# A change to a kernel

A Trainium2 kernel in raw Bass. Each change is traced through the code before it is run; then its result is given, and at the end why.

## The inputs

From the reference program:

~~~python
kernel_name = 'mk_adj_resnorm_d2_adj_r2_09e47f'
~~~

The reference program's inputs, by name, type and shape:

~~~text
x: float32 [8192, 64]
adj: float32 [8192, 8192]
L0_gnn_t: float32 [1]
L1_gnn_W_gat: float32 [64, 64]
L1_gnn_a_gat: float32 [128, 1]
L1_gnn_w_ih_e: float32 [192, 128]
L1_gnn_w_hh_e: float32 [192, 64]
L1_gnn_b_ih_e: float32 [192]
L1_gnn_b_hh_e: float32 [192]
L1_gnn_w_ih_n: float32 [192, 64]
L1_gnn_w_hh_n: float32 [192, 64]
L1_gnn_b_ih_n: float32 [192]
L1_gnn_b_hh_n: float32 [192]
~~~

## The kernel

This version passes the check below. Parts that the changes do not touch are left out, as marked.

~~~python
from contextlib import ExitStack
import concourse.bass as bass
from concourse import mybir
P = 128
Q = 32
G = P // Q
BANK = 512
D = 64
EPS = 1e-5
ALPHA = 0.2
NEG_INF = -9000000000000000.0
F_CONST, B_CONST, R_CONST = 1.0, 0.1, 0.01
# ... lines 13 to 23 left out
    def __init__(self, eng, sem, base=0):
        self.eng, self.sem, self.base, self.n = eng, sem, base, 0
# ... lines 26 to 29 left out
def build_gnn(nc, x, adj, w_gat, a_gat, w_ih_e, w_hh_e, b_ih_e, b_hh_e, w_ih_n, w_hh_n, b_ih_n, b_hh_n, out):
    N = adj.shape[0]
    GQ = N // G
    C = GQ // Q
    NB = N // P
    assert N % 8192 == 0 and x.shape[1] == D
    STRIP = 4 * BANK
    SPT = N // STRIP
    RING = 8
    TPB = RING // SPT
    LNG = 8
    GROUPS = C // LNG
    GC = C // 2
    XG = C // 4
    K = N // BANK
    UC = 16
    SLOTS = 4
    HC = 4
    RH = BANK // Q // 2
    U = 2 * (C // UC)
    MS = 4
    H = 2 * U
    RB = BANK // Q
    scratch = nc.dram_tensor("h_rows", (N, D), F32, kind="Internal").ap()
    stack = ExitStack()
    def sem(name):
        return stack.enter_context(nc.semaphore(name))
    def keep(name, shape, dt):
        return stack.enter_context(nc.sbuf_tensor(name, shape, dt))
    with stack:
        hk = keep("hk", [P, C, D], F32)
        parts = keep("parts", [P, C, 2, D], F32R)
        ring = keep("ring", [P, RING, STRIP], F32)
# ... lines 63 to 65 left out
        ps = stack.enter_context(nc.psum_tensor("ps", [P, 8, BANK], F32))
# ... lines 67 to 92 left out
        nat = keep("nat", [P, 4, D], F32)
        stage = keep("stage", [P, 4, D], F32)
# ... lines 95 to 102 left out
        xn = final[:, :, :].rearrange("p a m -> p (a m)").rearrange("p (c d) -> p c d", d=D)
        x2 = mask[:, :, :, :].rearrange("p s c i -> p (s c i)")
        slot_view = [at[:, i, :, :].rearrange("p c i -> p (c i)") for i in range(4)]
        pair = parts[:, C - 4:C, :, :].rearrange("p c e d -> p (c e d)").rearrange("p (t e m) -> p t e m", t=2, e=2)
# ... lines 107 to 110 left out
        sq = slot_view[3][:, 0:LNG * D].rearrange("p (c d) -> p c d", d=D)
# ... lines 112 to 115 left out
        wsum = [final[:, 2, :], at[:, 2, 1, :]]
        y = final[:, 7, 0:4 * D].rearrange("p (b d) -> p b d", d=D)
        yo = final[:, 7, 4 * D:8 * D].rearrange("p (b d) -> p b d", d=D)
        prob = [prob0, at[:, 2, 2, 0:4 * D].rearrange("p (b d) -> p b d", d=D)]
        ysq = hn[:, 0:4 * D].rearrange("p (b d) -> p b d", d=D)
        cnt = [tr, tz]
# ... lines 122 to 129 stand in the diff
        s_dsign = sem("diagonal_signs")
        s_raw = {prefix: [sem(f"{prefix}unit_loaded{i}") for i in range(SLOTS)] for prefix in ("f_", "g_")}
        s_miss, s_missed, s_flag = sem("misses_by_row"), sem("misses"), sem("flag_made")
        b = dict(locals())
        one_pass(nc, b)
def one_pass(nc, b):
    flag = b["flag"]
    first = First(nc, b)
    fast = Fast(nc, b, first)
    full = Full(nc, b)
    with nc.Block() as block:
        @block.sync
# ... lines 142 to 157 left out
            nc.tensor.matmul(b["ps"][0:1, HN, 0:b["K"]], b["one"][:, :], b["seen_k"][:, :], start=True,
                             stop=True).then_inc(b["s_missed"], 1)
# ... lines 160 to 185 left out
def load_unit(eng, b, prefix, k, v, groups=(0, 1, 2, 3)):
    RH, UC, GQ, slot = b["RH"], b["UC"], b["GQ"], v % b["SLOTS"]
    wide, rows = v // 2, v % 2
    raw = unit_view(b, slot).rearrange("p (f m) -> p f m", f=RH)
    for g in groups:
        eng.dma_start(
            raw[Q * g:Q * g + Q, :, :],
            b["adj"][bass.ds(k * BANK + rows * (RH * Q), RH * Q),
                     GQ * g + UC * Q * wide:GQ * g + UC * Q * (wide + 1)].rearrange(
                "(f ii) m -> ii f m", ii=Q)).then_inc(b["s_raw"][prefix][slot], 16)
def freed(v):
    return 4 * (v // 2) + v % 2 - 5
def unit_view(b, slot):
    return b["ring"][:, 2 * slot:2 * slot + 2, :].rearrange("p r m -> p (r m)")
def pair_view(t, pair):
    at = 2 * (pair % 2)
# ... lines 202 to 217 stand in the diff
    dve.wait_ge(fast.s["mask_ready"], K * b["H"])
    dve.wait_ge(b["s_counts"], 4)
    nc.vector.tensor_reduce(b["seen_k"][:, :], b["seen"][:, :].rearrange("p (k h) -> p k h", k=K), AX,
                            ALU.add).then_inc(s_miss, 1)
    nc.vector.tensor_reduce(b["count_k"][:, :], b["count"][:, :].rearrange("p (k e) -> p k e", k=K), AX,
                            ALU.add).then_inc(s_miss, 1)
    dve.wait_ge(s_miss, 2)
    nc.vector.tensor_tensor(out=b["seen_k"][:, :], in0=b["seen_k"][:, :], in1=b["count_k"][:, :],
                            op=ALU.subtract).then_inc(s_miss, 1)
    dve.wait_ge(b["s_missed"], 1)
    nc.vector.tensor_scalar(b["miss"][:, 0:K], b["ps"][0:1, HN, 0:K], 0.0, None, ALU.not_equal).then_inc(s_miss, 1)
    dve.wait_ge(s_miss, 4)
    nc.vector.tensor_reduce(b["miss"][:, K:K + 1], b["miss"][:, 0:K], AX, ALU.max).then_inc(s_miss, 1)
    dve.wait_ge(s_miss, 5)
    nc.vector.tensor_copy(b["flag"][:, :], b["miss"][:, K:K + 1]).then_inc(b["s_flag"], 1)
    dve.wait_ge(b["s_flag"], 1)
class First:
# ... lines 235 to 241 left out
        self.s = {n: b["sem"](n) for n in self.SEMS.split()}
        self.s_x = [b["sem"](f"x_loaded{i}") for i in range(4)]
        self.s_strip = [b["sem"](f"strip_loaded{i}") for i in range(b["RING"])]
        self.UNITS = b["LNG"] * b["SPT"]
    def load_x(self, eng, part):
        b = self.b
        cs = slice(part * b["C"] // 4, (part + 1) * b["C"] // 4)
        eng.dma_start(b["xn"][:, cs, :], b["x"].rearrange("(c p) d -> p c d", p=P)[:, cs, :]).then_inc(self.s_x[part], 16)
    def sync(self, sp):
        nc, b, s = self.nc, self.b, self.s
        N, STRIP, SPT, RING, TPB, C, adj = (b[n] for n in "N STRIP SPT RING TPB C adj".split())
# ... lines 253 to 255 left out
            sp.dma_start(b["ring"][:, slot, :], adj[bass.ds(P * tile, P), STRIP * strip:STRIP * (strip + 1)]
                         ).then_inc(self.s_strip[slot], 16)
        for part in range(4):
            sp.wait_ge(self.s_x[part], 16)
        for slot in range(RING):
            load(slot // SPT, slot % SPT, slot)
        with nc.allow_non_contiguous_dma(reason="the diagonal, once"):
            sp.dma_start(b["dnat"][:, :], adj.rearrange("i j -> (i j)")[0:N * N:N + 1].rearrange(
                "(b p) -> p b", p=P)).then_inc(s["diagonal_loaded"], 16)
        with sp.Fori(1, C // TPB) as body:
            for slot in range(RING):
                sp.wait_ge(s["gram_free"], 2 + (body - 1) * RING + slot + 1)
                carry(sp, b["s_carry"])
                sp.wait_ge(s["signs_summed"], (body - 1) * RING + slot + 1)
                carry(sp, b["s_carry"])
                load(body * TPB + slot // SPT, slot % SPT, slot)
# ... lines 272 to 278 stand in the diff
        pool.dma_start(wstage[0:D, 0, :], b["w_gat"]).then_inc(s_w, 16)
        for dup in range(2):
            for m in range(2):
                pool.dma_start(wstage[0:D, 2 + 6 * m + dup:2 + 6 * m + 6:2, :],
                               b["w_ih_e"].rearrange(gate_view, t=3)[:, :, D * m:D * m + D]).then_inc(s_w, 16)
# ... lines 284 to 292 left out
    def gpsimd(self, pool):
        nc, b, s = self.nc, self.b, self.s
        ident, pick, two, power, keep_x, sq, lsum = (b[n] for n in "ident pick two power keep_x sq lsum".split())
        LNG, XG, GC, GROUPS = b["LNG"], b["XG"], b["GC"], b["GROUPS"]
# ... lines 297 to 313 left out
        for half in range(2):
# ... lines 315 to 320 left out
        with pool.Fori(0, GROUPS - 1) as grp:
# ... lines 322 to 330 left out
            chain.after(nc.gpsimd.tensor_tensor(out=hg, in0=sq, in1=lsum[:, 1, :].unsqueeze(2).to_broadcast(wide),
                                                op=ALU.subtract))
            carry(pool, b["s_carry"])
            nc.gpsimd.tensor_tensor(out=sq, in0=hg, in1=hg, op=ALU.mult).then_inc(s["squares_ready"], 1)
            pool.wait_ge(s["variance_ready"], grp + 1)
            chain.after(nc.gpsimd.tensor_tensor(out=lsum[:, 3, :], in0=lsum[:, 2, :], in1=power[:, 0:LNG],
                                                op=ALU.pow))
# ... lines 338 to 354 stand in the diff
        pool.wait_ge(b["s_dsign"], 1)
        pool.wait_ge(s["signs_counted"], b["GROUPS"])
        nc.gpsimd.tensor_tensor(out=count[:, :], in0=count[:, :], in1=b["dsign"][:, :],
                                op=ALU.subtract).then_inc(s_counts, 1)
        pool.wait_ge(s_counts, 1)
# ... lines 360 to 363 left out
    def scalar(self, act):
        nc, b, s, ps = self.nc, self.b, self.s, self.b["ps"]
        x2, pair, signs, ring, rowsign = (b[n] for n in "x2 pair signs ring rowsign".split())
        LNG, SPT, RING, GROUPS, XG = (b[n] for n in "LNG SPT RING GROUPS XG".split())
        for part in range(2, 4):
            self.load_x(act, part)
        for q in range(XG):
            act.wait_ge(s["xt_transposed"], q + 1)
            nc.scalar.copy(x2[:, BANK * q:BANK * (q + 1)], ps[:, q % 4, :]).then_inc(s["high_ready"], 1)
        def make_pair(tile):
# ... lines 374 to 376 left out
            lo, hi = slice(0, D), slice(D, P)
# ... lines 378 to 388 left out
        nc.scalar.copy(wie[:, :, :, :].rearrange("p m t d -> p (m t d)"), ps[:, 5, 0:6 * D]).then_inc(kept, 1)
        nc.scalar.copy(whh[:, :, :].rearrange("p t (e d) -> p (t e) d", e=2),
                       ps[0:D, 6, 0:6 * D].rearrange("p (t d) -> p t d", d=D)).then_inc(kept, 1)
        nc.scalar.copy(wihn[:, :, :], ps[0:D, 4, D:4 * D].rearrange("p (t d) -> p t d", d=D)).then_inc(kept, 1)
        act.wait_ge(s["weight_products"], 1)
        nc.scalar.copy(va[:, 0, :], ps[:, 7, 0:2]).then_inc(kept, 1)
        nc.scalar.copy(va[:, 1, 0:1], ps[:, 7, 1:2]).then_inc(kept, 1)
        nc.scalar.copy(va[:, 1, 1:2], ps[:, 7, 0:1]).then_inc(kept, 1)
        nc.scalar.copy(w2[D:P, :, :], ps[D:P, 7, D:4 * D].rearrange("p (t d) -> p t d", d=D)).then_inc(kept, 1)
        act.wait_ge(kept, 9)
        nc.scalar.copy(w_edge[0:D, :, :], wie[0:D, 0, 0:2, :]).then_inc(kept, 1)
        nc.scalar.copy(w_edge[D:P, :, :], whh[:, 0:2, 0:D]).then_inc(kept, 1)
        nc.scalar.copy(w_node[0:D, :, :], whh[:, 0:2, D:2 * D]).then_inc(kept, 1)
        nc.scalar.copy(w_node[D:P, :, :], w2[D:P, 0:2, :]).then_inc(kept, 1)
        row_signs = rowsign.rearrange("p c s -> p (c s)")
        for unit in range(GROUPS * self.UNITS):
            grp, i = divmod(unit, self.UNITS)
            act.wait_ge(self.s_strip[unit % RING], (unit // RING + 1) * 16)
            if unit >= 2:
                act.wait_ge(s["signs_summed"], unit - 1)
            nc.scalar.activation(signs[:, unit % 2, :], ring[:, unit % RING, :], ACT.Sign,
                                 accum_out=row_signs[:, unit:unit + 1]).then_inc(s["signs_summed"], 1)
            tile = unit // SPT + 1
# ... lines 412 to 428 stand in the diff
        XG, SPT, TPB, RING, STRIP, C = (b[n] for n in "XG SPT TPB RING STRIP C".split())
        pe.wait_ge(s["ident_made"], 2)
        for q in range(XG):
            if q % (XG // 4) == 0:
                pe.wait_ge(self.s_x[q // (XG // 4)], 16)
            if q >= 4:
                pe.wait_ge(s["low_ready"], q - 3)
            for i in range(4):
                for half in range(2):
                    last = nc.tensor.matmul(ps[D * half:D * half + D, q % 4, P * i:P * i + P],
                                            xn[:, 4 * q + i, :], ident[:], start=True, stop=True,
                                            skip_group_check=True)
            last.then_inc(s["xt_transposed"], 1)
# ... lines 442 to 449 left out
        for o in range(6):
            last = nc.tensor.transpose(ps[0:D, 6, D * o:D * o + D], wstage[0:D, 14 + o, :], id64)
# ... lines 452 to 458 left out
        with pe.Fori(0, C // TPB) as body:
            for t in range(TPB):
                pe.wait_ge(s["pair_ready"], (body * TPB + t) * 3 + 3)
                for strip in range(SPT):
# ... lines 463 to 466 left out
                    for e in range(2):
                        for i in range(4):
                            cols = slice(STRIP * strip + BANK * i, STRIP * strip + BANK * (i + 1))
                            last = nc.tensor.matmul(ps[:, 4 * (n % 2) + i, :], pair[:, t % 2, e, :], x2[:, cols],
                                                    start=e == 0, stop=e == 1)
                    last.then_inc(s["gram_ready"], 1)
    def vector(self, dve):
        nc, b, s, ps = self.nc, self.b, self.s, self.b["ps"]
        x2, ring, bias, brz, bhn = (b[n] for n in "x2 ring bias brz bhn".split())
        RING, GROUPS, XG, C = b["RING"], b["GROUPS"], b["XG"], b["C"]
        hi = slice(D, P)
        dve.sem_inc(s["gram_free"], 2)
# ... lines 479 to 492 left out
        AT = {1: self.shift, 5: self.mean, 9: self.variance}
        def group(grp, first):
            chain = None if first else Chain(dve, s["vector_chain"], (grp - 1) * 3)
            for i in range(self.UNITS):
                if not first and i in AT:
                    AT[i](dve, grp - 1, chain)
                unit = grp * self.UNITS + i
# ... lines 500 to 530 left out
    def variance(self, dve, grp, chain):
# ... lines 532 to 539 left out
    def last_mean(self, dve):
        nc, b, chain = self.nc, self.b, self.chain
        hg, wide = self.last_group()
        lsum, sq, grp = b["lsum"], b["sq"], b["GROUPS"] - 1
# ... lines 544 to 549 left out
    def last_variance(self, dve):
        nc, b, chain = self.nc, self.b, self.chain
        hg, wide = self.last_group()
        lsum, sq, grp = b["lsum"], b["sq"], b["GROUPS"] - 1
        chain.after(nc.vector.tensor_tensor(out=hg, in0=sq, in1=lsum[:, 1, :].unsqueeze(2).to_broadcast(wide),
                                            op=ALU.subtract))
        chain.after(nc.vector.tensor_tensor(out=sq, in0=hg, in1=hg, op=ALU.mult))
# ... lines 557 to 561 left out
    def last_rows(self, dve):
# ... lines 563 to 568 left out
    def second_low(self, dve):
        nc, b = self.nc, self.b
        for q in (2, 3):
            cs = slice(q * b["C"] // 4, (q + 1) * b["C"] // 4)
            dve.wait_ge(b["s_hi"][1], q - 1)
            nc.vector.tensor_tensor(out=b["parts"][:, cs, 1, :], in0=b["hk"][:, cs, :],
                                    in1=b["parts"][:, cs, 0, :].bitcast(F32), op=ALU.subtract).then_inc(b["s_lo"][1], 1)
def make_not_diag(nc, pool, b):
    shift = b["U"] // 2
    nc.gpsimd.memset(b["not_diag"][:], 1.0).then_inc(b["s_nd"], 1)
    for g in range(G):
        pool.wait_ge(b["s_nd"], g + 1)
        nd = b["not_diag"][Q * g:Q * g + Q, g * shift + shift - 1, :]
        nc.gpsimd.affine_select(out=nd, in_=nd, compare_op=ALU.not_equal, fill=0.0, base=0,
                                pattern=[[-1, Q]], channel_multiplier=1).then_inc(b["s_nd"], 1)
    pool.wait_ge(b["s_nd"], G + 1)
def no_diagonal(nc, pool, b, prefix, k, u):
    U, UC, RH, SLOTS = b["U"], b["UC"], b["RH"], b["SLOTS"]
    start = (u % 2) * RH * Q
    raw = unit_view(b, u % SLOTS)[:, start:start + Q]
    diag = bass.AP(tensor=raw.tensor, offset=raw.offset, ap=[list(raw.ap[0]), [UC * Q + Q, RH], [1, Q]])
    pool.wait_ge(b["s_raw"][prefix][u % SLOTS], (k * (U // SLOTS) + u // SLOTS + 1) * (16 * G))
    carry(pool, b["s_carry"])
    return nc.gpsimd.tensor_tensor(
        out=diag, in0=diag,
        in1=b["not_diag"][:, bass.ds(k + (U // 2 - 1 - u // 2), 1), :].to_broadcast([P, RH, Q]), op=ALU.mult)
ACC_T, ACC_S, ACC_C = 0, 1, 2
# ... lines 596 to 641 stand in the diff
        H, HC, RH = self.H, b["HC"], b["RH"]
        lo, hi = slice(0, D), slice(D, P)
        sums, wsum, lows, co, ls, y = b["sums"][0], b["wsum"][0], b["lows"], b["co"], b["ls"], b["y"]
        hT, tr, tz, hn, nn = b["hT"], b["tr"], b["tz"], b["hn"], b["nn"]
        wide = [P, 4, D]
        CHAIN = 19
        def of(table, k):
            return b[table][:, bass.ds(k * 4, 4)]
        def turn(k, half, first):
            n = k * H + half
            pair, rows = half // 2, half % 2
            v = 2 * (pair // 2) + rows
            if pair % 2 == 0:
                dve.wait_ge(s["diagonal_out"], k * self.U + v + 1)
            if not (first and half < 4):
                dve.wait_ge(s["weighed_done"], n - rows - 2)
                dve.wait_ge(s["mask_ready"], n - rows - 2)
            raw = unit_view(b, v % b["SLOTS"]).rearrange("p (f c q) -> p f c q", f=RH, q=Q)
            to = pair_view(b["at"], pair)[:, :, RH * Q * rows:RH * Q * (rows + 1)]
            nc.vector.transpose(
# ... lines 662 to 669 stand in the diff
            nc.vector.tensor_tensor(out=sums[lo, :], in0=ps[lo, ACC_S, :], in1=lows[lo, :],
                                    op=ALU.add).then_inc(s["summed"], 1)
        def softmax(k, c):
            a, top = co[:, 0, :, 0], co[:, 2, :, 0]
            dve.wait_ge(s["by_row_ready"], k + 1)
# ... lines 675 to 679 left out
            c.after(nc.vector.tensor_tensor(out=co[:, 3, :, 0], in0=a, in1=top, op=ALU.subtract))
            nc.vector.tensor_scalar(co[:, 3, :, 1], top, -1.0, NEG_INF, ALU.mult, ALU.add).then_inc(s["logits_ready"], 1)
        def probabilities(k, c):
# ... lines 683 to 691 left out
        def scale(k, c):
            dve.wait_ge(s["probabilities_spread"], k + 1)
            dve.wait_ge(s["weighed_summed"], k + 1)
            nc.vector.tensor_tensor(out=wsum[hi, :], in0=ps[hi, IN, :], in1=wsum[hi, :],
                                    op=ALU.mult).then_inc(s["scaled"], 1)
        def reset(k, c):
            dve.wait_ge(s["tanh_r_ready"], k + 1)
            dve.wait_ge(s["h_part_ready"], k + 1)
            dve.wait_ge(s["gates"], k * 3 + 2)
            c.after(nc.vector.scalar_tensor_tensor(out=hn, in0=tr, scalar=1.0, in1=hn, op0=ALU.add, op1=ALU.mult))
            nc.vector.tensor_tensor(out=hn, in0=ps[:, IN, :], in1=hn, op=ALU.add).then_inc(s["new_input_ready"], 1)
        def update(k, c):
            dve.wait_ge(s["new_ready"], k + 1)
            dve.wait_ge(s["ht_ready"], (k + 1) * 3)
            dve.wait_ge(s["tanh_z_ready"], k + 1)
            c.after(nc.vector.tensor_tensor(out=hT, in0=hT, in1=nn, op=ALU.subtract))
            c.after(nc.vector.scalar_tensor_tensor(out=tz, in0=tz, scalar=1.0, in1=hT, op0=ALU.add, op1=ALU.mult))
            nc.vector.scalar_tensor_tensor(out=hT, in0=tz, scalar=0.5, in1=nn, op0=ALU.mult,
                                           op1=ALU.add).then_inc(s["state_ready"], 1)
        def residual(k, c):
            dve.wait_ge(s["turned_back"], k + 1)
# ... lines 713 to 721 stand in the diff
            c.after(nc.vector.tensor_tensor(out=y, in0=y, in1=ls[:, 1, :].unsqueeze(2).to_broadcast(wide),
                                            op=ALU.subtract))
        def variance(k, c):
# ... lines 725 to 763 stand in the diff
            if not (first and half < MS):
                act.wait_ge(s["added_done"], n - half % 2 - 2)
            cols = slice(RH * Q * (half % 2), RH * Q * (half % 2 + 1))
            nc.scalar.activation(
                pair_view(b["mask"], half // 2)[:, :, cols], pair_view(b["at"], half // 2)[:, :, cols].bitcast(U32),
                ACT.Sign, accum_out=b["seen"][:, bass.ds(n, 1)]).then_inc(s["mask_ready"], 1)
# ... lines 770 to 787 stand in the diff
        def exps(k):
            act.wait_ge(s["logits_ready"], k + 1)
            nc.scalar.activation(b["co"][:, 4, :, 0:2], b["co"][:, 3, :, 0:2], ACT.Exp).then_inc(s["exps_ready"], 1)
        def state_in(k):
            act.wait_ge(s["ht_turned"], k + 1)
            nc.scalar.copy(b["hT"], ps[:, MISC, :]).then_inc(s["ht_ready"], 1)
            nc.scalar.copy(b["sums"][0][hi, :], ps[hi, MISC, :]).then_inc(s["ht_ready"], 1)
            nc.scalar.copy(b["wsum"][0][lo, :], ps[lo, MISC, :]).then_inc(s["ht_ready"], 1)
        def gates(k):
            act.wait_ge(s["gates"], k * 3 + 1)
            nc.scalar.activation(b["tr"], ps[:, R, :], ACT.Tanh, bias=b["brz"][:, 0:1],
                                 scale=0.5).then_inc(s["tanh_r_ready"], 1)
            nc.scalar.activation(b["hn"], ps[:, HN, :], ACT.Identity, bias=b["bhn"][:, 0:1],
                                 scale=0.5).then_inc(s["h_part_ready"], 1)
            act.wait_ge(s["gates"], k * 3 + 3)
            nc.scalar.activation(b["tz"], ps[:, Z, :], ACT.Tanh, bias=b["brz"][:, 1:2],
                                 scale=0.5).then_inc(s["tanh_z_ready"], 1)
        def new(k):
# ... lines 806 to 825 stand in the diff
        with act.Fori(1, self.K - 1) as k:
# ... lines 827 to 833 stand in the diff
        lo, hi = slice(0, D), slice(D, P)
        h, parts = b["hk"], b["parts"][:, :, :, :].rearrange("p c e d -> p c (e d)")
        sums, wsum = b["sums"][0], b["wsum"][0]
# ... lines 837 to 846 stand in the diff
                o = ps[D * (cl % 2):D * (cl % 2) + D, ACC_T, :]
                last = mm(o, h[:, c, :], b["at"][:, half % 4, cl, :], start=c < 2, stop=c >= H * HC - 2)
            last.then_inc(s["weighed_done"], 1)
        def add(k, half, first):
            if half == 0 and not first:
                pe.wait_ge(s["added_low_copied"], k)
                pe.wait_ge(s["summed"], k)
            if first and half in (0, H // 2):
                pe.wait_ge(b["s_lo"][half // (H // 2)], 1 + half // (H // 2))
            pe.wait_ge(s["mask_ready"], k * H + half - half % 2 + 2)
            for cl in range(HC):
                c = half * HC + cl
                last = mm(ps[:, ACC_S, :], parts[:, c, :], b["mask"][:, half % MS, cl, :], start=c == 0,
                          stop=c == H * HC - 1)
            last.then_inc(s["added_done"], 1)
        def turn_h(k):
            pe.wait_ge(s["staged_loaded"], (k + 1) * 16)
            pe.wait_ge(s["y_read"], k + 1)
            for i in range(4):
                for half in range(2):
                    last = mm(ps[D * half:D * half + D, MISC, P * i:P * i + P], b["stage"][:, i, :], b["ident"][:],
                              start=True, stop=True)
            last.then_inc(s["ht_turned"], 1)
        def small(k):
            pe.wait_ge(s["summed"], k + 1)
            for q in range(4):
                last = mm(ps[:, HN, q:q + 1], sums[lo, P * q:P * q + P], b["va"][lo, 0, 0:1], start=True, stop=True)
            last.then_inc(s["by_row_ready"], 1)
        def spread(k):
            pe.wait_ge(s["probabilities_ready"], k + 1)
            for q in range(4):
                last = mm(ps[hi, IN, P * q:P * q + P], b["prob"][0][:, q, :], b["ident"][:, :], start=True, stop=True)
            last.then_inc(s["probabilities_spread"], 1)
        def gates(k):
# ... lines 881 to 883 left out
            def r_or_z(t, bank):
                mm(ps[lo, bank, :], b["w_edge"][:, t, :], sums, start=True, stop=True)
                mm(ps[hi, bank, :], b["w_node"][:, t, :], wsum, start=True, stop=True,
                   skip_group_check=True).then_inc(s["gates"], 1)
            r_or_z(0, R)
            mm(ps[lo, IN, :], b["wie"][lo, 0, 2, :], sums[lo, :], start=True, stop=True)
            mm(ps[hi, IN, :], b["w2"][hi, 2, :], wsum[hi, :], start=True, stop=True,
               skip_group_check=True).then_inc(s["gates"], 1)
            r_or_z(1, Z)
        def back(k):
            pe.wait_ge(s["state_ready"], k + 1)
            for q in range(4):
# ... lines 896 to 906 stand in the diff
                    for half in (2 * pair, 2 * pair + 1):
                        add(k, half, first)
        block(0, True, None)
        with pe.Fori(1, self.K) as k:
            block(k, False, k - 1)
        block(None, False, self.K - 1)
class Full:
    SEMS = (
        "diagonal_out turned split_ready mask_ready weighed_done added_done weighed_low_copied "
        "added_low_copied count_copied added_copied weighed_copied summed by_row_ready "
        "probabilities_ready exps_ready logits_ready probabilities_spread scaled ht_turned ht_ready "
# ... lines 918 to 920 left out
    def __init__(self, nc, b):
        self.nc, self.b = nc, b
        self.s = {n: b["sem"]("g_" + n) for n in self.SEMS.split()}
        self.N, self.K, self.U, self.H = b["N"], b["K"], b["U"], b["H"]
# ... lines 925 to 930 left out
    def sync(self, sp):
        b, s, U = self.b, self.s, self.U
        slots = b["SLOTS"]
# ... lines 934 to 949 left out
    def vector(self, dve):
        nc, b, s, ps = self.nc, self.b, self.s, self.b["ps"]
        H, HC, RB, N = self.H, b["HC"], b["RB"], self.N
        hi = slice(D, P)
        CHAIN = 32
        def turn(k, half):
            n = k * H + half
            wide, part = half // 4, half % 4
            if part == 0:
                dve.wait_ge(s["diagonal_out"], k * self.U + 2 * wide + 2)
            raw = b["ring"][:, 4 * (wide % 2):4 * (wide % 2) + 4, :].rearrange("p r m -> p (r m)").rearrange(
                "p (f c q) -> p f c q", f=RB, q=Q)
            nc.vector.transpose(
                b["at"][:, 0, :, :].rearrange("p c (f q) -> p f c q", q=Q),
                raw[:, :, HC * part:HC * part + HC, :]).then_inc(s["turned"], 1)
            dve.wait_ge(s["turned"], n + 1)
            for i, sign in enumerate((1.0, -1.0)):
                m = n * 2 + i
                dve.wait_ge(s["added_done"], m + 1)
                dve.wait_ge(s["weighed_done"], m + 1)
                nc.vector.tensor_scalar(b["at"][:, 1, :, :], b["at"][:, 0, :, :], sign, 0.0,
                                        ALU.mult, ALU.max).then_inc(s["split_ready"], 1)
                nc.vector.tensor_scalar(b["mask"][:, 0, :, :], b["at"][:, 0, :, :], sign, 0.0,
                                        ALU.mult, ALU.is_gt).then_inc(s["mask_ready"], 1)
                dve.wait_ge(s["split_ready"], m + 1)
                dve.wait_ge(s["mask_ready"], m + 1)
        def evac(k, c):
            dve.wait_ge(s["added_done"], self.products_done(k))
            for i in range(2):
                wsum, sums = b["wsum"][i][hi, :], b["sums"][i][0:D, :]
                nc.vector.tensor_copy(wsum, ps[hi, 3 * i + ACC_T, :]).then_inc(s["weighed_copied"], 1)
# ... lines 981 to 983 left out
                c.after(nc.vector.tensor_tensor(out=wsum, in0=wsum, in1=b["lows"][hi, :], op=ALU.add))
                dve.wait_ge(s["added_copied"], k * 2 + i + 1)
                dve.wait_ge(s["added_low_copied"], k * 2 + i + 1)
                nc.vector.tensor_tensor(out=sums, in0=sums, in1=b["lows"][0:D, :], op=ALU.add).then_inc(s["summed"], 1)
        def softmax(k, c):
# ... lines 989 to 1012 left out
        def probabilities(k, c):
# ... lines 1014 to 1027 left out
        def scale(k, c):
# ... lines 1029 to 1033 left out
        def reset(k, c):
# ... lines 1035 to 1041 left out
        def update(k, c):
# ... lines 1043 to 1059 left out
            nc.vector.tensor_tensor(out=y, in0=y, in1=b["nat"][:, :, :],
                                    op=ALU.add).then_inc(s["rows_used"], 1)
# ... lines 1062 to 1068 left out
            nc.vector.tensor_scalar(ls[:, 2, :], ls[:, 0, :], 1.0 / D, EPS, ALU.mult, ALU.add).then_inc(s["variance_ready"], 1)
        def result(k, c):
            dve.wait_ge(s["rstd_ready"], k + 1)
            dve.wait_ge(s["stored"], k * 16 + 16)
            nc.vector.tensor_tensor(out=b["yo"], in0=b["y"],
                                    in1=b["ls"][:, 3, :].unsqueeze(2).to_broadcast([P, 4, D]),
                                    op=ALU.mult).then_inc(s["result_ready"], 1)
# ... lines 1076 to 1082 left out
        dve.sem_inc(s["y_read"], 1)
        dve.sem_inc(s["rows_used"], 1)
        dve.sem_inc(s["stored"], 16)
        self.each_block(dve, body)
    def scalar(self, act):
        nc, b, s, ps = self.nc, self.b, self.s, self.b["ps"]
        hi = slice(D, P)
        def chunk_rows(k):
            return b["scratch"][bass.ds(k * BANK, BANK), :].rearrange("(b p) d -> p b d", p=P)
        def body(k, first):
# ... lines 1093 to 1113 left out
            nc.scalar.activation(b["tr"], ps[:, R, :], ACT.Tanh, bias=b["brz"][:, 0:1],
                                 scale=0.5).then_inc(s["tanh_r_ready"], 1)
            nc.scalar.activation(b["hn"], ps[:, HN, :], ACT.Identity, bias=b["bhn"][:, 0:1],
                                 scale=0.5).then_inc(s["h_part_ready"], 1)
# ... lines 1118 to 1128 left out
    def tensor(self, pe):
        nc, b, s, ps = self.nc, self.b, self.s, self.b["ps"]
        H, HC = self.H, b["HC"]
        lo, hi = slice(0, D), slice(D, P)
        h, parts = b["hk"], b["parts"][:, :, :, :].rearrange("p c e d -> p c (e d)")
# ... lines 1134 to 1203 left out
        pe.sem_inc(s["weighed_done"], 1)
        pe.sem_inc(s["added_done"], 1)
# ... lines 1206 to 1223 left out
~~~

## The check

Each version is built for the chip and then run in the instruction-level simulator with its race detector on. The run must end, and the outputs must be finite and agree with the reference within bounds. A version can fail by a data race, a semaphore race, a deadlock, NaN or inf, wrong values, a read of memory that it has not written, or a refusal by the build. The simulator fills memory that was never written with NaN and refuses most reads of bytes that still belong to an earlier tile. The race detector takes semaphore waits and drains, with what follows from them, as order. Queue order serves between TensorE's matmuls and transposes, except in the row-tile case below; on another engine it does not order a compute instruction's write after an earlier compute instruction's read, whatever the distance. It also counts as data races, when nothing orders them, two engines on one PSUM bank and 32-partition quadrant, reads included; two matmuls from different row tiles of one tiling mode into one bank and quadrant; and two Pool instructions in which different Q7 cores both read or both write the same 16 partitions, the cores being counted from each operand's start partition. A wait on an engine's compute instruction covers its earlier compute instructions. Most reads of SBUF or PSUM bytes last written under another tensor's name are refused, padding included.

## Change 1, to the kernel above

~~~diff
--- before.py
+++ after.py
@@ -122,8 +122,8 @@
         lows = nn
         s_carry = sem("carries_waits")
         s_nd = sem("not_diag_made")
-        s_scr = sem("h_stored")
-        s_hk = [sem("h_back_even"), sem("h_back_odd")]
+        s_scr, s_scr_last = sem("h_stored"), sem("h_last_stored")
+        s_hk, s_hk_last = [sem("h_back_even"), sem("h_back_odd")], sem("h_last_back")
         s_hi = [sem("high_first_half"), sem("high_second_half")]
         s_lo = [sem("low_first_half"), sem("low_second_half")]
         s_counts = sem("counts_ready")
@@ -202,16 +202,19 @@
     return t[:, at:at + 2, :, :].rearrange("p s c i -> p (s c) i")
 def h_rows(b, grp):
     return b["scratch"][P * b["LNG"] * grp:P * b["LNG"] * (grp + 1), :]
-def store_rows(eng, b, s_ln, grp):
+def wait_half_back(eng, b, half):
+    eng.wait_ge(b["s_hk"][half], 16 * (G - half))
+    if half == 1:
+        eng.wait_ge(b["s_hk_last"], 16)
+def store_rows(eng, b, s_ln, grp, stored):
     LNG = b["LNG"]
     eng.wait_ge(s_ln, grp + 1)
     eng.dma_start(h_rows(b, grp).rearrange("(c p) d -> p c d", p=P),
-                  b["xn"][:, LNG * grp:LNG * (grp + 1), :]).then_inc(b["s_scr"], 16)
-def rows_back(eng, b, grp):
+                  b["xn"][:, LNG * grp:LNG * (grp + 1), :]).then_inc(stored, 16)
+def rows_back(eng, b, grp, back):
     g, half, GC = grp // 2, grp % 2, b["GC"]
-    eng.wait_ge(b["s_scr"], 16 * (grp + 1))
     eng.dma_start(b["hk"][Q * g:Q * g + Q, GC * half:GC * (half + 1), :],
-                  h_rows(b, grp).rearrange("(c q) d -> q c d", q=Q)).then_inc(b["s_hk"][half], 16)
+                  h_rows(b, grp).rearrange("(c q) d -> q c d", q=Q)).then_inc(back, 16)
 def compare(nc, dve, b, fast):
     K, s_miss = b["K"], b["s_miss"]
     assert BANK * b["N"] < 1 << 24
@@ -272,7 +275,7 @@
         for u in range(b["SLOTS"]):
             sp.wait_ge(s["gram_free"], 2 + C * SPT - RING + 2 * (u + 1))
             sp.wait_ge(s["signs_summed"], C * SPT - RING + 2 * (u + 1))
-            load_unit(sp, b, "f_", 0, u)
+            load_unit(sp, b, "f_", 0, u, (0, 1))
     def load_weights(self, pool):
         nc, b, s_w, wstage = self.nc, self.b, self.s["weights_loaded"], self.b["wstage"]
         gate_view = "(t n) k -> n t k"
@@ -338,17 +341,17 @@
             carry(pool, b["s_carry"])
             nc.gpsimd.tensor_tensor(out=hg, in0=hg, in1=lsum[:, 3, :].unsqueeze(2).to_broadcast(wide),
                                     op=ALU.mult).then_inc(s["ln_done"], 1)
-        hk, parts = b["hk"], b["parts"]
-        pool.wait_ge(b["s_hk"][0], 16 * G)
-        nc.gpsimd.tensor_copy(parts[:, 0:GC, 0, :], hk[:, 0:GC, :]).then_inc(b["s_hi"][0], 1)
-        pool.wait_ge(b["s_hi"][0], 1)
-        nc.gpsimd.tensor_tensor(out=parts[:, 0:GC, 1, :], in0=hk[:, 0:GC, :],
-                                in1=parts[:, 0:GC, 0, :].bitcast(F32), op=ALU.subtract).then_inc(b["s_lo"][0], 1)
     def last_power(self, pool):
         nc, b, s = self.nc, self.b, self.s
         pool.wait_ge(s["variance_ready"], b["GROUPS"])
         nc.gpsimd.tensor_tensor(out=b["lsum"][:, 3, :], in0=b["lsum"][:, 2, :], in1=b["power"][:, 0:b["LNG"]],
                                 op=ALU.pow).then_inc(s["rstd_ready"], 1)
+    def first_low(self, pool):
+        nc, b = self.nc, self.b
+        pool.wait_ge(b["s_hi"][0], 2)
+        nc.gpsimd.tensor_tensor(out=b["parts"][:, 0:b["GC"], 1, :], in0=b["hk"][:, 0:b["GC"], :],
+                                in1=b["parts"][:, 0:b["GC"], 0, :].bitcast(F32),
+                                op=ALU.subtract).then_inc(b["s_lo"][0], 1)
     def count_rows(self, pool):
         nc, b, s = self.nc, self.b, self.s
         count, some, off, zeros, s_counts = b["count"], b["some"], b["off"], b["zeros"], b["s_counts"]
@@ -412,17 +415,27 @@
             if unit % SPT == 1 and tile < GROUPS * LNG:
                 make_pair(tile)
             if grp and i == 14:
-                store_rows(act, b, s["ln_done"], grp - 1)
-            if grp and i == 20:
-                rows_back(act, b, grp - 1)
+                store_rows(act, b, s["ln_done"], grp - 1, b["s_scr"])
+            if grp and i == 24:
+                act.wait_ge(b["s_scr"], 16 * grp)
+                rows_back(act, b, grp - 1, b["s_hk"][(grp - 1) % 2])
+            done = unit - (GROUPS * self.UNITS - RING)
+            if done in (3, 5, 7):
+                self.first_unit(act, done // 2 - 1)
+        self.first_unit(act, b["SLOTS"] - 1)
         act.wait_ge(s["diagonal_loaded"], 16)
         nc.scalar.activation(b["dsign"][:, :], b["dnat"][:, :], ACT.Sign).then_inc(b["s_dsign"], 1)
-    def second_high(self, act):
+    def first_unit(self, act, u):
+        strips = self.UNITS * self.b["GROUPS"] - self.b["RING"] + 2 * (u + 1)
+        act.wait_ge(self.s["signs_summed"], strips)
+        act.wait_ge(self.s["gram_free"], 2 + strips)
+        load_unit(act, self.b, "f_", 0, u, (2, 3))
+    def high(self, act, half):
         nc, b = self.nc, self.b
-        act.wait_ge(b["s_hk"][1], 16 * G)
-        for q in (2, 3):
+        wait_half_back(act, b, half)
+        for q in (2 * half, 2 * half + 1):
             cs = slice(q * b["C"] // 4, (q + 1) * b["C"] // 4)
-            nc.scalar.copy(b["parts"][:, cs, 0, :], b["hk"][:, cs, :]).then_inc(b["s_hi"][1], 1)
+            nc.scalar.copy(b["parts"][:, cs, 0, :], b["hk"][:, cs, :]).then_inc(b["s_hi"][half], 1)
     def tensor(self, pe):
         nc, b, s, ps = self.nc, self.b, self.s, self.b["ps"]
         ident, xn, wstage, wT, x2, pair = (b[n] for n in "ident xn wstage wT x2 pair".split())
@@ -596,46 +609,65 @@
 R, Z, IN, HN, MISC = 3, 4, 5, 6, 7
 class Fast:
     SEMS = (
-        "diagonal_out turned mask_ready weighed_done added_done weighed_low_copied added_low_copied "
+        "diagonal_out turned mask_ready weighed_done added_done weighed_copied added_low_copied "
         "weighed_summed summed by_row_ready logits_ready exps_ready probabilities_ready "
         "probabilities_spread scaled ht_turned ht_ready gates tanh_r_ready tanh_z_ready h_part_ready "
-        "new_input_ready new_ready state_ready turned_back y_read rows_loaded rows_used variance_ready "
+        "new_input_ready new_ready state_ready turned_back y_read rows_used variance_ready "
         "rstd_ready result_ready stored staged_loaded chain")
     def __init__(self, nc, b, first):
         self.nc, self.b, self.first = nc, b, first
         self.s = {n: b["sem"]("f_" + n) for n in self.SEMS.split()}
         self.N, self.K, self.U, self.H = b["N"], b["K"], b["U"], b["H"]
     def sync(self, sp):
-        b, s, U = self.b, self.s, self.U
+        b, s, U, K = self.b, self.s, self.U, self.K
         slots = b["SLOTS"]
-        last = b["GROUPS"] - 1
-        for u in range(slots, U):
-            if u == slots:
-                store_rows(sp, b, self.first.s["ln_done"], last)
-            if u == slots + 1:
-                rows_back(sp, b, last)
-            sp.wait_ge(s["turned"], freed(u))
-            load_unit(sp, b, "f_", 0, u, (0, 1))
-        with sp.Fori(1, self.K) as k:
-            for u in range(U):
+        def store(k):
+            sp.wait_ge(s["result_ready"], k + 1)
+            sp.dma_start(b["out"][bass.ds(k * BANK, BANK), :].rearrange("(b p) d -> p b d", p=P),
+                         b["yo"]).then_inc(s["stored"], 16)
+        def block(k, first, old):
+            for u in range(slots if first else 0, U):
                 sp.wait_ge(s["turned"], k * (2 * U) + freed(u))
                 load_unit(sp, b, "f_", k, u, (0, 1))
+                if old is not None and u == slots:
+                    store(old)
+        block(0, True, None)
+        block(1, False, None)
+        with sp.Fori(2, K) as k:
+            block(k, False, k - 2)
+        store(K - 2)
+        store(K - 1)
+        sp.wait_ge(s["stored"], 16 * (K + 1))
     def gpsimd(self, pool):
         nc, b, s = self.nc, self.b, self.s
         def power(k):
             pool.wait_ge(s["variance_ready"], k + 1)
             nc.gpsimd.tensor_tensor(out=b["ls"][:, 3, :], in0=b["ls"][:, 2, :], in1=b["power"][:, 0:4],
                                     op=ALU.pow).then_inc(s["rstd_ready"], 1)
-        def block(k, first):
+        def rows(k):
+            pool.wait_ge(s["rows_used"], k + 1)
+            pool.dma_start(b["stage"][:, :, :], b["scratch"][bass.ds(k * BANK, BANK), :].rearrange(
+                "(b p) d -> p b d", p=P)).then_inc(s["staged_loaded"], 16)
+        def block(k, prev):
             for u in range(self.U):
                 no_diagonal(nc, pool, b, "f_", k, u).then_inc(s["diagonal_out"], 1)
-                if first and u == 1:
-                    self.first.last_power(pool)
-        block(0, True)
+                if prev is None and u == 0:
+                    self.first.first_low(pool)
+                if prev is None and u == 1:
+                    pool.wait_ge(b["s_scr_last"], 16)
+                    rows_back(pool, b, last, b["s_hk_last"])
+                if prev is not None and u == 0:
+                    rows(prev)
+        last = b["GROUPS"] - 1
+        self.first.last_power(pool)
+        store_rows(pool, b, self.first.s["ln_done"], last, b["s_scr_last"])
+        block(0, None)
         self.first.count_rows(pool)
+        pool.wait_ge(b["s_scr"], 16 * last)
         with pool.Fori(1, self.K) as k:
-            block(k, False)
+            block(k, k - 1)
             power(k - 1)
+        rows(self.K - 1)
         power(self.K - 1)
     def vector(self, dve):
         nc, b, s, ps = self.nc, self.b, self.s, self.b["ps"]
@@ -662,8 +694,8 @@
                 to.rearrange("p c (f q) -> p f c q", q=Q),
                 raw[:, :, 2 * HC * (pair % 2):2 * HC * (pair % 2 + 1), :]).then_inc(s["turned"], 1)
         def weighed_sum(k, c):
-            dve.wait_ge(s["weighed_low_copied"], k + 1)
-            nc.vector.tensor_tensor(out=wsum[hi, :], in0=ps[hi, ACC_T, :], in1=lows[hi, :],
+            dve.wait_ge(s["weighed_copied"], 2 * k + 2)
+            nc.vector.tensor_tensor(out=wsum[hi, :], in0=wsum[hi, :], in1=lows[hi, :],
                                     op=ALU.add).then_inc(s["weighed_summed"], 1)
         def added_sum(k, c):
             dve.wait_ge(s["added_low_copied"], k + 1)
@@ -713,9 +745,9 @@
             nc.vector.tensor_tensor(
                 out=y, in0=ps[:, MISC, 0:4 * D].rearrange("p (b d) -> p b d", d=D),
                 in1=of("dnat", k).unsqueeze(2).to_broadcast(wide), op=ALU.mult).then_inc(s["y_read"], 1)
-            dve.wait_ge(s["rows_loaded"], (k + 1) * 16)
+            dve.wait_ge(s["staged_loaded"], (k + 1) * 16)
             dve.wait_ge(s["y_read"], k + 2)
-            nc.vector.tensor_tensor(out=y, in0=y, in1=b["nat"][:, :, :], op=ALU.add).then_inc(s["rows_used"], 1)
+            nc.vector.tensor_tensor(out=y, in0=y, in1=b["stage"][:, :, :], op=ALU.add).then_inc(s["rows_used"], 1)
             dve.wait_ge(s["rows_used"], k + 2)
             c.after(nc.vector.tensor_reduce(ls[:, 0, :], y, AX, ALU.add))
             c.after(nc.vector.tensor_scalar(ls[:, 1, :], ls[:, 0, :], 1.0 / D, None, ALU.mult))
@@ -725,39 +757,41 @@
             c.after(nc.vector.tensor_tensor(out=b["ysq"], in0=y, in1=y, op=ALU.mult))
             c.after(nc.vector.tensor_reduce(ls[:, 0, :], b["ysq"], AX, ALU.add))
             nc.vector.tensor_scalar(ls[:, 2, :], ls[:, 0, :], 1.0 / D, EPS, ALU.mult, ALU.add).then_inc(s["variance_ready"], 1)
-        def result(k, c):
+        def result(k):
             dve.wait_ge(s["rstd_ready"], k + 1)
             dve.wait_ge(s["stored"], k * 16 + 16)
             nc.vector.tensor_tensor(out=b["yo"], in0=y, in1=ls[:, 3, :].unsqueeze(2).to_broadcast(wide),
                                     op=ALU.mult).then_inc(s["result_ready"], 1)
-        AT = {3: (weighed_sum,), 4: (added_sum,), 6: (softmax, probabilities), 8: (scale,), 10: (reset,), 11: (update,),
-              14: (residual,), 15: (variance,), 16: (result,)}
-        SEAM = {1: self.first.last_mean, 2: self.first.last_variance, 3: self.first.last_rows, 8: self.first.second_low}
-        def block(k, first, prev):
+        AT = {4: (added_sum,), 5: (weighed_sum,), 6: (softmax,), 7: (probabilities,), 10: (scale,), 12: (reset,),
+              13: (update,), 15: (residual,), 16: (variance,)}
+        SEAM = {0: (self.first.last_mean, self.first.last_variance, self.first.last_rows), 8: (self.first.second_low,)}
+        def block(k, prev, old):
             c = None if prev is None else Chain(dve, s["chain"], prev * CHAIN)
             for half in range(H + 1):
-                if first and half in SEAM:
-                    SEAM[half](dve)
+                for step in SEAM.get(half, ()) if prev is None else ():
+                    step(dve)
+                if old is not None and half == 1:
+                    result(old)
                 for step in AT.get(half, ()) if c is not None else ():
                     step(prev, c)
                 if k is not None and half < H:
-                    turn(k, half, first)
+                    turn(k, half, prev is None)
             assert c is None or c.n == CHAIN, c.n
         dve.sem_inc(s["y_read"], 1)
         dve.sem_inc(s["rows_used"], 1)
         dve.sem_inc(s["stored"], 16)
         dve.wait_ge(self.first.s["signs_summed"], self.first.UNITS * b["GROUPS"])
         dve.wait_ge(self.first.s["gram_free"], 2 + self.first.UNITS * b["GROUPS"])
-        block(0, True, None)
-        with dve.Fori(1, self.K) as k:
-            block(k, False, k - 1)
-        block(None, False, self.K - 1)
+        block(0, None, None)
+        block(1, 0, None)
+        with dve.Fori(2, self.K) as k:
+            block(k, k - 1, k - 2)
+        block(None, self.K - 1, self.K - 2)
+        result(self.K - 1)
     def scalar(self, act):
         nc, b, s, ps = self.nc, self.b, self.s, self.b["ps"]
         H, U, MS, RH = self.H, self.U, b["MS"], b["RH"]
         lo, hi = slice(0, D), slice(D, P)
-        def chunk_rows(k):
-            return b["scratch"][bass.ds(k * BANK, BANK), :].rearrange("(b p) d -> p b d", p=P)
         def sign(k, half, first, last):
             n = k * H + half
             act.wait_ge(s["turned"], n + 1)
@@ -770,18 +804,10 @@
             u = 2 * (half // 4 + 2) + half % 2
             if half % 4 >= 2 and (u < U or not last):
                 load_unit(act, b, "f_", k + u // U, u % U, (2, 3))
-        def staged_rows(k, first):
-            if first:
-                act.wait_ge(b["s_scr"], 16 * b["GROUPS"])
-            else:
-                act.wait_ge(s["ht_turned"], k)
-            act.dma_start(b["stage"][:, :, :], chunk_rows(k)).then_inc(s["staged_loaded"], 16)
-        def rows(k):
-            act.wait_ge(s["rows_used"], k + 1)
-            act.dma_start(b["nat"][:, :, :], chunk_rows(k)).then_inc(s["rows_loaded"], 16)
-        def weighed_low(k):
+        def weighed_copies(k):
             act.wait_ge(s["weighed_done"], (k + 1) * H)
-            nc.scalar.copy(b["lows"][hi, :], ps[lo, ACC_T, :]).then_inc(s["weighed_low_copied"], 1)
+            nc.scalar.copy(b["lows"][hi, :], ps[lo, ACC_T, :]).then_inc(s["weighed_copied"], 1)
+            nc.scalar.copy(b["wsum"][0][hi, :], ps[hi, ACC_T, :]).then_inc(s["weighed_copied"], 1)
         def added_low(k):
             act.wait_ge(s["added_done"], (k + 1) * H)
             nc.scalar.copy(b["lows"][lo, :], ps[hi, ACC_S, :]).then_inc(s["added_low_copied"], 1)
@@ -806,20 +832,14 @@
             act.wait_ge(s["new_input_ready"], k + 1)
             nc.scalar.activation(b["nn"], b["hn"], ACT.Tanh,
                                  bias=b["bias"][:, 0, 2:3]).then_inc(s["new_ready"], 1)
-        def store(k):
-            act.wait_ge(s["result_ready"], k + 1)
-            act.dma_start(b["out"][bass.ds(k * BANK, BANK), :].rearrange("(b p) d -> p b d", p=P),
-                          b["yo"]).then_inc(s["stored"], 16)
-        AT = {1: (weighed_low, rows), 2: (added_low,), 5: (exps,), 6: (state_in,), 9: (gates,), 10: (new,), 16: (store,)}
+        AT = {1: (weighed_copies,), 2: (added_low,), 6: (exps,), 7: (state_in,), 11: (gates,), 12: (new,)}
         def block(k, first, prev, last):
             for half in range(H + 1):
                 if prev is not None:
                     for step in AT.get(half, ()):
                         step(prev)
-                if k is not None and half == 7:
-                    if first:
-                        self.first.second_high(act)
-                    staged_rows(k, first)
+                if first and half in (0, 7):
+                    self.first.high(act, 1 if half else 0)
                 if k is not None and half < H:
                     sign(k, half, first, last)
         block(0, True, None, False)
@@ -827,7 +847,6 @@
             block(k, False, k - 1, False)
         block(self.K - 1, False, self.K - 2, True)
         block(None, False, self.K - 1, True)
-        act.wait_ge(s["stored"], 16 * (self.K + 1))
     def tensor(self, pe):
         nc, b, s, ps = self.nc, self.b, self.s, self.b["ps"]
         H, HC, MS = self.H, b["HC"], b["MS"]
@@ -837,10 +856,9 @@
         mm = nc.tensor.matmul
         def weigh(k, half, first):
             if half == 0 and not first:
-                pe.wait_ge(s["weighed_low_copied"], k)
-                pe.wait_ge(s["weighed_summed"], k)
+                pe.wait_ge(s["weighed_copied"], 2 * k)
             if first and half in (0, H // 2):
-                pe.wait_ge(b["s_hk"][half // (H // 2)], 16 * G)
+                wait_half_back(pe, b, half // (H // 2))
             pe.wait_ge(s["turned"], k * H + half - half % 2 + 2)
             for cl in range(HC):
                 c = half * HC + cl
@@ -896,11 +914,11 @@
                 last = mm(ps[:, MISC, D * q:D * q + D], b["hT"][:, P * q:P * q + P], b["two"][:, :],
                           start=True, stop=True)
             last.then_inc(s["turned_back"], 1)
-        AT = {0: turn_h, 1: small, 2: spread, 3: gates, 5: back}
+        AT = {1: (small,), 2: (turn_h,), 3: (spread,), 4: (gates,), 6: (back,)}
         def block(k, first, prev):
             for pair in range(H // 2):
-                if prev is not None and pair in AT:
-                    AT[pair](prev)
+                for step in AT.get(pair, ()) if prev is not None else ():
+                    step(prev)
                 if k is not None:
                     for half in (2 * pair, 2 * pair + 1):
                         weigh(k, half, first)
~~~

### Trace

1. Hunks in order.
 - `s_scr_last` and `s_hk_last` are new semaphores.
 - `store_rows` and `rows_back` take their semaphore as an argument, and `wait_half_back` is new.
 - First.sync loads units 0 to 3 for groups (0, 1) only.
 - The Pool high/low copy is removed and `first_low` added.
 - Act gains `first_unit` (groups 2, 3) and `high`, and `rows_back` moves to i == 24.
 - Fast.sync now stores `out`.
 - Pool now loads `stage`, stores the last row group and brings it back.
 - DVE: `weighed_sum` reads `wsum`; `residual` reads `stage`; `result` is delayed one block; the steps are reordered and SEAM's halves 1 to 3 collapsed to half 0.
 - Act: `weighed_copies` replaces `weighed_low`, and `staged_rows`, `rows` and `store` are removed.
 - PE: new waits, and AT shifts.

2. Sizes at N = 8192: GQ 2048, C 64, SPT 4, TPB 2, GROUPS 8, UNITS 32, K 16, U 8, H 16, GC 32.

3. Do the half-back counts match? Act brings back groups 0..6. Even groups 0, 2, 4, 6 give `s_hk[0]` = 64 = 16*(4-0). Odd groups 1, 3, 5 give `s_hk[1]` = 48 = 16*(4-1). Group 7 gives `s_hk_last` = 16. All three waits are full totals, so no partial DMA increment can meet them. `s_scr` is waited at 16*grp before the next store is issued, so each wait names everything issued. Pool waits 112 = 16*7 after block 0 and has also waited `s_scr_last`, so every scratch row is in place before `rows(0)`.

4. Initial units. Act at done = 3, 5, 7 calls u = 0, 1, 2; u = 0 waits `signs_summed` 250 and `gram_free` 252 after unit 251 was issued. Units 248 and 249 occupied slots 0 and 1, which is what unit 0 overwrites. u = 3 waits 256 and 258 after the loop. The last pair is made at unit 249, so nothing PE needs from act lies behind these waits. SP adds 32 and act 32, which makes the 64 that `no_diagonal` waits for. Groups (0, 1) and (2, 3) are disjoint partitions.

5. SEAM at half 0. DVE formerly waited on `diagonal_out` 1 before `last_mean`, and that wait covered Pool's group 6 work. Is `lsum` now raced? `last_variance` rewrites `lsum[:, 2]`, which Pool's pow for group 6 reads. Act at grp 7, i = 14 waits `ln_done` 7, carried by Pool's last instruction of that group. Later act signs raise `signs_summed`, and DVE waits for 256 before `block(0, None, None)`. The order survives the move by that route.

6. Seam deadlock? Pool's `last_power` waits `variance_ready` 8 from `last_variance`; `last_rows` consumes the power; Pool's `store_rows` waits `ln_done` 8; then u = 0 runs. Act half 0 runs `high(0)` needing only `s_hk[0]`. `first_low` waits `s_hi[0]` 2, exactly two copies. After u = 1, Pool waits `s_scr_last` and issues `rows_back`. Act at half 7 needs `s_hk_last`; signs 4..6 need `added_done` up to 4, given by PE after `s_lo[0]`. DVE half 8 waits `s_hi[1]` 1 then 2, both from act half 7. PE half 8 waits `s_lo[1]` 2. No cycle.
 `high(1)` overwrites `pair` in chunks 60..63, but act already waited `gram_free` 258. Any other aliases of `parts` would be in left-out lines.

7. Steady block, for previous block j while turning j+1.
 - PE pair 0: `weigh` waits `weighed_copied` 2(j+1), given by act at half 1. `add` waits `summed`, given by DVE at half 4; beside `diagonal_out`, turns 0..3 need only the old block's weighs and masks.
 - Pair 1 `small`, DVE 6 softmax, act 6 exps, DVE 7 probabilities.
 - PE pair 2 `turn_h`, act 7 `state_in`; pair 3 `spread`, DVE 10 `scale` (turn 9 needs weighs up to 6, from pair 2).
 - Pair 4 `gates`, act 11, DVE 12 reset (turn 11 needs 8, from pair 3), act 12 `new`, DVE 13 update, PE pair 6 `back`, DVE 15 residual, 16 variance. Every edge points back to something reachable.

8. `wsum[hi]` is now written by act. PE read it in gates(j-1), and act's own gates step waited `gates` 3(j-1)+3, whose matmul is the last of those reads. DVE's `scale` precedes those matmuls through `scaled`, a wait in a left-out line. `weighed_sum` waits 2k+2, both copies; its operands start at partition 64 alike. ACT may read PSUM, so the copy is legal.

9. `lows` is `nn`. Act writes `lows[hi]` for j after `weighed_done` (j+1)*16; PE got there through `turned` 16j+16, a DVE instruction after update(j-1) at half 13, which covers its read of `nn`. `new` overwrites after `new_input_ready`, later than both sums. That closes both directions.

10. PSUM. ACC_T is read only by act and PE waits both copies. HN: `small(k)` waits `summed`, which follows act's `added_low` and thus its earlier read. MISC: `turn_h` waits `y_read` k+1, including the seed 1, so residual(k-1) has read it; `back` follows `ht_ready` through update. IN: `spread` follows DVE's earlier reads through `probabilities_ready`.

11. `stage`, now serving both readers. rows(k) waits `rows_used` k+1: seed 1 plus k residuals, so residual(k-1) has read it, and that waited `turned_back`, behind PE's `turn_h(k-1)`. Both readers of k wait `staged_loaded` 16(k+1), and rows(k+1) is not issued before residual(k). No mixed counts.

12. Delayed `result`. Block k half 1 does result(k-2): Pool's power(k-2) ended Pool's block k-1, after variance(k-2) at the end of DVE block k-1. Then residual(k-1) rewrites `y` at half 15. DVE's queue order does not cover that, but turn(k, 1) raises `turned`, act signs on it, and later turns wait `mask_ready`, which orders result's read. In the last block there are no turns; the chained operations, by their name and use, wait on DVE instructions after result(14), though `Chain` is left out. Power(k-1) rewrites `ls[:, 3]` after `variance_ready`, later than that read.

13. Stores. SP block k, u = 4, waits `turned` 16k+3, then `result_ready` k-1, given at DVE half 1. result(k) waits `stored` 16k+16 = seed plus k stores. The tail: store(14), store(15), wait 272 = 16 + 256. `yo` cannot be overwritten early.

14. `final[:, 7]` is group 7 of `xn`. Its store is confirmed by `s_scr_last`, then `rows_back`, PE's weigh at half 8 and `weighed_done`, which DVE waits in block 0, well before `y` is written. `CHAIN` stays 19, since no chained operation was added or removed. Chain bases are 0 for block 1 and 19(k-1) after.

15. Weighing. No fault appears in the printed lines. The riskiest change is `last_mean` moved ahead of the `diagonal_out` wait; act's `ln_done` wait at i == 14 followed by DVE's wait on all signs closes it. Doubt remains over left-out aliases and over Full, which might still wait the old `s_scr` total. The forecast is a pass.

Verdict before the run: it passes the check (chance of passing: 82 in 100).

### Result

The version passed the check. It also gave the right result on a Trainium2 chip.

## Why change 1 passed

A near version failed with a data race:

~~~text
RaceCondition: Single-core race (core 0)
WRITE(ring) without proper synchronization with prior op READ(ring) which is Activation instruction #496, but this WRITE is only synchronized with Activation instructions through #493. The current op is SDMA packets on HWDGE queue of Activation (qActDynamicHW) engines 0,1,2,3,4,5,6,7,8,9,10,11,12,13,14,15 (#22 on engine 0).
Prior Instruction I-1685 : ACT Activation wait:S[signs_summed]>=253 out=[dt.bfloat16@at_set+4096:[[16384, 128], [1, 2048]], dt.float32@at_set+7422:[[8192, 128], [1, 1]]] in=[dt.float32@ring_set+12288:[[16384, 128], [1, 2048]], 0, 1, 0] func=ActivationFunctionType.Sign  update:S[signs_summed]++1
[cut]
~~~

From that version to this one:

~~~diff
--- before.py
+++ after.py
@@ -427,5 +427,7 @@
         nc.scalar.activation(b["dsign"][:, :], b["dnat"][:, :], ACT.Sign).then_inc(b["s_dsign"], 1)
     def first_unit(self, act, u):
-        act.wait_ge(self.s["gram_free"], 2 + self.UNITS * self.b["GROUPS"] - self.b["RING"] + 2 * (u + 1))
+        strips = self.UNITS * self.b["GROUPS"] - self.b["RING"] + 2 * (u + 1)
+        act.wait_ge(self.s["signs_summed"], strips)
+        act.wait_ge(self.s["gram_free"], 2 + strips)
         load_unit(act, self.b, "f_", 0, u, (2, 3))
     def high(self, act, half):
~~~

The easiest break is in `first_unit`: Act queues a DMA into ring slots that its own Sign activations have just read. With N = 8192, u = 3 gives `strips` = 248 + 8 = 256, and the load overwrites slots 6 and 7, last read by units 254 and 255. `act.wait_ge(self.s["signs_summed"], strips)` needs all 256 signs complete. The `gram_free` wait at 258 covers the other count.

The near version had only the `gram_free` wait. Its message names I-1685, a Sign waiting `signs_summed` 253, which is unit 254, reading at element 12288 = 6 * 2048, slot 6. The write is SDMA on Act's own HWDGE queue, ordered only through Activation #493 while the read is #496. So `gram_free` did not cover that sign, and standing earlier in Act's program gave no order to the DMA.

The deciding rule, that semaphore waits give order and Act's queue does not order a write after an earlier read, comes from the check and this message. The Trainium skill's DMA page adds that a wait before a DMA happens on the issuing sequencer. SP's half of the same loads keeps both waits in First.sync. The near version on a chip is not run.

The trace in hindsight. The forecast was right. Step 4 decided it: it recounts 250 and 252 and matches units 248 and 249 to slots 0 and 1, but never says that Act's own reads need the `signs_summed` wait; step 15 ranks another place riskiest. Step 10, "ACC_T is read only by act", holds for Fast alone: Full's `evac` also copies `ps[hi, 3 * i + ACC_T, :]` on DVE. The other recounted numbers stand. Steps 6, 8 and 12 rest partly on left-out aliases, gates lines and `Chain`. The pass settles, for the simulated run, the doubts about aliases and about a stale `s_scr` wait on the path that ran; whether Full ran is not shown.

To carry over. When a DMA load is moved onto the queue of an engine that also reads the overwritten buffer, check for a wait on that engine's own completed reads, beside the wait on the other consumers.
